# A change to a kernel

A Trainium2 kernel in Tile. Each change is traced through the code before it is run; then its result is given, and at the end why.

## The reference

~~~python
import numpy as np
import jax
import jax.numpy as jnp
def _softmax(x, axis=-1):
    return jax.nn.softmax(x, axis=axis)
def _gelu(x):
    return jax.nn.gelu(x, approximate=True)
def _silu(x):
    return jax.nn.silu(x)
def _sigmoid(x):
    return jax.nn.sigmoid(x)
def _layernorm(x, axis=-1, eps=1e-5):
    m = jnp.mean(x, axis=axis, keepdims=True)
    v = jnp.var(x, axis=axis, keepdims=True)
    return (x - m) / jnp.sqrt(v + eps)
def _scatter_add(tgt, idx, src, axis=0):
    return tgt.at[idx].add(src)
def _segment_sum(src, seg, n):
    return jax.ops.segment_sum(src, seg, n)
kernel_name = 'mk_conv_seq_d1_conv_nhwc128_f3ea0d'
def setup_inputs(seed: int = 0):
    np.random.seed(seed)
    _w = jnp.asarray
    def _rec_inputs():
        import jax
        import jax.numpy as jnp
        _gk = jax.random.key(seed)
        x = 7.22e-05 + 1 * jax.random.normal(jax.random.fold_in(_gk, 1), (2, 256, 128, 128), jnp.float32)
        return x
    x = _rec_inputs()
    def _L0_conv_setup():
        import jax, jax.numpy as jnp
        import numpy as np
        B, T, FB, C = (2, 256, 128, 128)
        H_T, H_F, BAND = (4, 4, 16)
        INNER = 4 * C
        def _ln(x, w, b, eps=1e-05):
            mu = x.mean(-1, keepdims=True)
            var = ((x - mu) ** 2).mean(-1, keepdims=True)
            return (x - mu) * jax.lax.rsqrt(var + eps) * w + b
        def _mha(x, wi, bi, wo, bo, h, mask):
            c = x.shape[-1]
            dh = c // h
            qkv = x @ wi.T + bi
            q, k, v = jnp.split(qkv, 3, axis=-1)
            split = lambda t: t.reshape(t.shape[:-1] + (h, dh)).swapaxes(-2, -3)
            q, k, v = (split(q), split(k), split(v))
            scores = jnp.einsum('...hqd,...hkd->...hqk', q, k) * (1.0 / np.sqrt(dh)) + mask
            attn = jax.nn.softmax(scores, axis=-1)
            o = jnp.einsum('...hqk,...hkd->...hqd', attn, v)
            o = o.swapaxes(-2, -3).reshape(x.shape)
            return o @ wo.T + bo
        def _causal_mask(n):
            i = jnp.arange(n)
            return jnp.where(i[:, None] >= i[None, :], 0.0, -jnp.inf).astype(jnp.float32)
        def _band_mask(n, band):
            i = jnp.arange(n)
            return jnp.where(jnp.abs(i[:, None] - i[None, :]) <= band, 0.0, -jnp.inf).astype(jnp.float32)
        key = jax.random.key(seed)
        ks = jax.random.split(key, 8)
        g = lambda k, shp: jax.random.normal(k, shp, jnp.float32) * 0.02
        return {'x': jax.random.normal(ks[0], (B, T, FB, C), jnp.float32), 'ln_t_w': jnp.ones((C,), jnp.float32), 'ln_t_b': jnp.zeros((C,), jnp.float32), 't_wi': g(ks[1], (3 * C, C)), 't_bi': jnp.zeros((3 * C,), jnp.float32), 't_wo': g(ks[2], (C, C)), 't_bo': jnp.zeros((C,), jnp.float32), 'ln_f_w': jnp.ones((C,), jnp.float32), 'ln_f_b': jnp.zeros((C,), jnp.float32), 'f_wi': g(ks[3], (3 * C, C)), 'f_bi': jnp.zeros((3 * C,), jnp.float32), 'f_wo': g(ks[4], (C, C)), 'f_bo': jnp.zeros((C,), jnp.float32), 'ln_n_w': jnp.ones((C,), jnp.float32), 'ln_n_b': jnp.zeros((C,), jnp.float32), 'w1': g(ks[5], (INNER, C)), 'b1': jnp.zeros((INNER,), jnp.float32), 'w2': g(ks[6], (C, INNER)), 'b2': jnp.zeros((C,), jnp.float32)}
    _L0_conv_all = _L0_conv_setup()
    _L0_conv_in = {k: v for k, v in _L0_conv_all.items() if k in ('ln_t_w', 'ln_t_b', 't_wi', 't_bi', 't_wo', 't_bo', 'ln_f_w', 'ln_f_b', 'f_wi', 'f_bi', 'f_wo', 'f_bo', 'ln_n_w', 'ln_n_b', 'w1', 'b1', 'w2', 'b2', )}
    del _L0_conv_all
    return {
        "x": x,
        "L0_conv_ln_t_w": _L0_conv_in["ln_t_w"],
        "L0_conv_ln_t_b": _L0_conv_in["ln_t_b"],
        "L0_conv_t_wi": _L0_conv_in["t_wi"],
        "L0_conv_t_bi": _L0_conv_in["t_bi"],
        "L0_conv_t_wo": _L0_conv_in["t_wo"],
        "L0_conv_t_bo": _L0_conv_in["t_bo"],
        "L0_conv_ln_f_w": _L0_conv_in["ln_f_w"],
        "L0_conv_ln_f_b": _L0_conv_in["ln_f_b"],
        "L0_conv_f_wi": _L0_conv_in["f_wi"],
        "L0_conv_f_bi": _L0_conv_in["f_bi"],
        "L0_conv_f_wo": _L0_conv_in["f_wo"],
        "L0_conv_f_bo": _L0_conv_in["f_bo"],
        "L0_conv_ln_n_w": _L0_conv_in["ln_n_w"],
        "L0_conv_ln_n_b": _L0_conv_in["ln_n_b"],
        "L0_conv_w1": _L0_conv_in["w1"],
        "L0_conv_b1": _L0_conv_in["b1"],
        "L0_conv_w2": _L0_conv_in["w2"],
        "L0_conv_b2": _L0_conv_in["b2"],
    }
def reference(x, L0_conv_ln_t_w, L0_conv_ln_t_b, L0_conv_t_wi, L0_conv_t_bi, L0_conv_t_wo, L0_conv_t_bo, L0_conv_ln_f_w, L0_conv_ln_f_b, L0_conv_f_wi, L0_conv_f_bi, L0_conv_f_wo, L0_conv_f_bo, L0_conv_ln_n_w, L0_conv_ln_n_b, L0_conv_w1, L0_conv_b1, L0_conv_w2, L0_conv_b2):
    import jax
    import jax.numpy as jnp
    def _L0_conv_ref(x, ln_t_w, ln_t_b, t_wi, t_bi, t_wo, t_bo, ln_f_w, ln_f_b, f_wi, f_bi, f_wo, f_bo, ln_n_w, ln_n_b, w1, b1, w2, b2):
        import jax, jax.numpy as jnp
        import numpy as np
        B, T, FB, C = (2, 256, 128, 128)
        H_T, H_F, BAND = (4, 4, 16)
        INNER = 4 * C
        def _ln(x, w, b, eps=1e-05):
            mu = x.mean(-1, keepdims=True)
            var = ((x - mu) ** 2).mean(-1, keepdims=True)
            return (x - mu) * jax.lax.rsqrt(var + eps) * w + b
        def _mha(x, wi, bi, wo, bo, h, mask):
            c = x.shape[-1]
            dh = c // h
            qkv = x @ wi.T + bi
            q, k, v = jnp.split(qkv, 3, axis=-1)
            split = lambda t: t.reshape(t.shape[:-1] + (h, dh)).swapaxes(-2, -3)
            q, k, v = (split(q), split(k), split(v))
            scores = jnp.einsum('...hqd,...hkd->...hqk', q, k) * (1.0 / np.sqrt(dh)) + mask
            attn = jax.nn.softmax(scores, axis=-1)
            o = jnp.einsum('...hqk,...hkd->...hqd', attn, v)
            o = o.swapaxes(-2, -3).reshape(x.shape)
            return o @ wo.T + bo
        def _causal_mask(n):
            i = jnp.arange(n)
            return jnp.where(i[:, None] >= i[None, :], 0.0, -jnp.inf).astype(jnp.float32)
        def _band_mask(n, band):
            i = jnp.arange(n)
            return jnp.where(jnp.abs(i[:, None] - i[None, :]) <= band, 0.0, -jnp.inf).astype(jnp.float32)
        cm = _causal_mask(x.shape[1])
        bm = _band_mask(x.shape[2], BAND)
        xt = _ln(x, ln_t_w, ln_t_b).transpose(0, 2, 1, 3)
        x = x + _mha(xt, t_wi, t_bi, t_wo, t_bo, H_T, cm).transpose(0, 2, 1, 3)
        xf = _ln(x, ln_f_w, ln_f_b)
        x = x + _mha(xf, f_wi, f_bi, f_wo, f_bo, H_F, bm)
        xn = _ln(x, ln_n_w, ln_n_b)
        h = jax.nn.gelu(xn @ w1.T + b1, approximate=False)
        x = x + (h @ w2.T + b2)
        return x
    def _gn(v, G=32, eps=1e-5):
        B_, H_, W_, C_ = v.shape
        g = v.reshape(B_, H_, W_, G, C_ // G)
        m = jnp.mean(g, axis=(1, 2, 4), keepdims=True)
        s = jnp.var(g, axis=(1, 2, 4), keepdims=True)
        return ((g - m) / jnp.sqrt(s + eps)).reshape(v.shape)
    def _ln_c(v, eps=1e-6):
        m = jnp.mean(v, axis=-1, keepdims=True)
        s = jnp.var(v, axis=-1, keepdims=True)
        return (v - m) / jnp.sqrt(s + eps)
    def _ln_t(v, eps=1e-5):
        m = jnp.mean(v, axis=-1, keepdims=True)
        s = jnp.var(v, axis=-1, keepdims=True)
        return (v - m) / jnp.sqrt(s + eps)
    def _to_tokens(v):
        B_, H_, W_, C_ = v.shape
        return v.reshape(B_, H_ * W_, C_)
    def _from_tokens(t, like):
        return t.reshape(like.shape)
    x = _L0_conv_ref(x, L0_conv_ln_t_w, L0_conv_ln_t_b, L0_conv_t_wi, L0_conv_t_bi, L0_conv_t_wo, L0_conv_t_bo, L0_conv_ln_f_w, L0_conv_ln_f_b, L0_conv_f_wi, L0_conv_f_bi, L0_conv_f_wo, L0_conv_f_bo, L0_conv_ln_n_w, L0_conv_ln_n_b, L0_conv_w1, L0_conv_b1, L0_conv_w2, L0_conv_b2)
    return x
~~~

## The kernel

This version passes the check below. Parts that the changes do not touch are left out, as marked.

~~~python
import math
from contextlib import ExitStack
from functools import partial
import concourse.bass as bass
import concourse.tile as tile
from concourse import mybir
from concourse.masks import make_identity
from concourse._compat import with_exitstack
F32 = mybir.dt.float32
BF16 = mybir.dt.bfloat16
I32 = mybir.dt.int32
AF = mybir.ActivationFunctionType
# ... lines 13 to 16 left out
P = 128
H = 4
D = 32
BAND = 16
EPS = 1e-5
NEG = -1e38
NT = 4
GA = 8
GB = 16
RUN = 32
SAFE = 30.0
LIMIT = 60.0
BANK = 512
HALF = P // 2
LARGE = 1e20
EXP_SET = "natural_log_exp_and_others"
class Consts:
    pass
def load_constants(ctx, tc, x, t_wiT, t_woT, f_wiT, f_woT, w1T, w2T, cols, rows):
    nc = tc.nc
    B, T, FB, C = x.shape
    k = Consts()
    k.NI = w1T.shape[1] // P
    const = ctx.enter_context(tc.tile_pool(name="const", bufs=1))
    k.const = const
    k.cols = const.tile([P, 16], F32, name="cols_sb")
# ... lines 43 to 47 left out
    for i in range(NT):
        f = i // (T // P) * NT
        nc.sync.dma_start(k.x0[rows_of(i)], BoundedPath.of_times(x[0], i, slice(f, f + NT)))
# ... lines 51 to 55 left out
    k.woT = (weight(t_woT, C, "t_woT_sb"), weight(f_woT, C, "f_woT_sb"))
    k.w1T = weight(w1T, k.NI * P, "w1T_sb")
    k.w2T = const.tile([P, k.NI, C], F32, name="w2T_sb")
# ... lines 59 to 63 left out
    dram = ctx.enter_context(tc.tile_pool(name="dram", bufs=1, space=DRAM))
    k.x1 = [dram.tile([T, FB, C], F32, name=f"x1_{b}") for b in range(B)]
    return k
def shifted_path(tc, k, x, out):
    nc = tc.nc
    B, T, FB, C = x.shape
    NI = k.NI
    NC_T = T // P
    scale = 1.0 / math.sqrt(D)
    with ExitStack() as ctx:
        gconst = ctx.enter_context(tc.tile_pool(name="gconst", bufs=1))
        xpool = ctx.enter_context(tc.tile_pool(name="gx", bufs=3))
        work = ctx.enter_context(tc.tile_pool(name="gwork", bufs=3))
        small = ctx.enter_context(tc.tile_pool(name="gsmall", bufs=6))
        ps_s = ctx.enter_context(tc.tile_pool(name="gps_s", bufs=2, space=PSUM))
        ps = ctx.enter_context(tc.tile_pool(name="gps", bufs=4, space=PSUM))
# ... lines 80 to 96 left out
        for i in (2, 7):
            t = gconst.tile([P, 1], F32, name=f"bqs{i}")
            nc.vector.tensor_scalar_mul(t, k.cols[:, i : i + 1], scale)
            bqs.append(t)
        def col(i):
            return k.cols[:, i : i + 1]
        def norm_transposed(src, w_col, b_col):
            stats = small.tile([P, NT, 6], F32, name="stats")
            mv = small.tile([P, NT, 2], F32, name="mv")
# ... lines 106 to 108 left out
            rstd = small.tile([P, NT], F32, name="rstd")
            nc.gpsimd.tensor_scalar(rstd, mv[:, :, 1], EPS, None, ALU.add)
            nc.gpsimd.tensor_tensor(rstd, rstd, k.mhalf, ALU.pow)
            xh = work.tile([P, NT, C], F32, name="xh")
            xp = ps.tile([P, NT * P], F32, name="xp", tag="ps")
            for i in range(NT):
                nc.vector.tensor_scalar(
                    xh[:, i, :], src(i), mv[:, i, 0:1], rstd[:, i : i + 1], ALU.subtract, ALU.mult
                )
                nc.tensor.transpose(xp[:, i * P : (i + 1) * P], xh[:, i, :], k.ident)
            xnT = work.tile([P, NT * P], F32, name="xnT")
            nc.scalar.activation(xnT, xp, AF.Identity, bias=col(b_col), scale=col(w_col))
            return xnT
        def attention(src, dst, which, banks, mask, exp_after):
            c0 = 5 * which
            xnT = norm_transposed(src, c0, c0 + 1)
            wi, wo = k.wiT[which], k.woT[which]
            qp = ps.tile([P, NT * P], F32, name="qp", tag="ps")
            nc.tensor.matmul(qp, wi[:, 0:C], xnT, start=True, stop=True)
            qT = work.tile([P, NT * P], F32, name="qT")
            nc.scalar.activation(qT, qp, AF.Identity, bias=bqs[which], scale=scale)
            kp = ps.tile([P, NT * P], F32, name="kp", tag="ps")
            nc.tensor.matmul(kp, wi[:, C : 2 * C], xnT, start=True, stop=True)
            kT = work.tile([P, NT * P], F32, name="kT")
            nc.scalar.activation(kT, kp, AF.Identity, bias=col(c0 + 3), scale=1.0)
            vp = ps.tile([P, NT, C], F32, name="vp", tag="ps")
            for i in range(NT):
                nc.tensor.matmul(
                    vp[:, i], xnT[:, i * P : (i + 1) * P], wi[:, 2 * C : 3 * C], start=True, stop=True
                )
            v = work.tile([P, NT, C], F32, name="v")
            nc.vector.tensor_copy(v, vp)
            pT = {}
            for bi, (rows_, _) in enumerate(banks):
                nb = sum(len(ks) for _, _, ks in rows_)
                nr = len(rows_)
                for hp in range(H // 2):
# ... lines 146 to 222 left out
            oT = work.tile([P, NT * P], F32, name="oT")
            nc.scalar.activation(oT, op, AF.Identity, bias=col(c0 + 4), scale=1.0)
            yp = ps.tile([P, NT, C], F32, name="yp", tag="ps")
# ... lines 226 to 242 left out
        for b in range(B):
            xv = x[b].rearrange("(o p) f c -> p o f c", p=P)
            x1v = k.x1[b].rearrange("(o p) f c -> p o f c", p=P)
            for f0 in range(0, FB, GA):
# ... lines 247 to 249 left out
                for g in range(0, GA, seq_per):
                    cur = xt[:, g : g + seq_per].rearrange("p f o c -> p (f o) c")
                    rd = work.tile([P, NT, C], F32, name="rd")
                    nc.gpsimd.tensor_tensor(
                        rd, cur, k.rows[:, 0:1, :].to_broadcast([P, NT, C]), ALU.add
# ... lines 255 to 262 left out
        for b in range(B):
            x1v = k.x1[b].rearrange("t f c -> f t c")
            outv = out[b].rearrange("t f c -> f t c")
            for t0 in range(0, T, GB):
                xt = xpool.tile([P, GB, C], F32, name="xb", tag="x")
                nc.sync.dma_start(xt, x1v[:, t0 : t0 + GB, :])
                x2 = xpool.tile([P, GB, C], F32, name="x2", tag="x2", bufs=2)
                nc.gpsimd.tensor_tensor(
                    x2, xt, k.rows[:, 1:2, :].to_broadcast([P, GB, C]), ALU.add
# ... lines 272 to 278 left out
                for g in range(0, GB, NT):
                    cur = x2[:, g : g + NT, :]
                    xnT = norm_transposed(lambda i: cur[:, i, :], 10, 11)
                    hT = work.tile([P, NI, NT * P], F32, name="hT", bufs=2)
                    for j in range(NI):
                        hp_ = ps.tile([P, NT * P], F32, name="hp", tag="ps")
                        nc.tensor.matmul(hp_, k.w1T[:, j * P : (j + 1) * P], xnT, start=True, stop=True)
                        e = nc.scalar.activation(hT[:, j, :], hp_, AF.Gelu, bias=col(12 + j), scale=1.0)
                        order_act(e, after)
                        last_gelu[0] = e.ins
                    res = work.tile([P, NT, C], F32, name="res")
                    nc.gpsimd.tensor_tensor(
                        res, cur, k.rows[:, 2:3, :].to_broadcast([P, NT, C]), ALU.add
                    )
                    zp = ps.tile([P, NT, C], F32, name="zp", tag="ps")
                    for i in range(NT):
                        for j in range(NI):
                            nc.tensor.matmul(
                                zp[:, i], hT[:, j, i * P : (i + 1) * P], k.w2T[:, j, :],
                                start=(j == 0), stop=(j == NI - 1),
                            )
                    nc.vector.tensor_tensor(res, zp, res, ALU.add)
                    nc.sync.dma_start(outv[:, t0 + g : t0 + g + NT, :], res)
def fold(tc, k):
    nc = tc.nc
    const = k.const
    C = P
    scale = 1.0 / math.sqrt(D)
# ... lines 307 to 309 left out
    k.ones = const.tile([P, P], F32, name="ones")
    nc.vector.memset(k.ones, 1.0)
    k.wf, k.bq = [], []
    tests = const.tile([P, 6], F32, name="tests")
    with tc.tile_pool(name="foldp", bufs=2) as fp, tc.tile_pool(name="foldps", bufs=1, space=PSUM) as pp:
# ... lines 315 to 318 left out
        for a in range(2):
            c0 = 5 * a
            wf = const.tile([P, 3 * C], F32, name=f"wf{a}")
            vector.tensor_scalar(wf[:, 0:C], k.wiT[a][:, 0:C], col(c0), scale, ALU.mult, ALU.mult)
            vector.tensor_scalar(wf[:, C : 3 * C], k.wiT[a][:, C : 3 * C], col(c0), None, ALU.mult)
            bq = const.tile([P, 1], F32, name=f"bq{a}")
            vector.tensor_scalar(bq, bp[:, a : a + 1], col(c0 + 2), scale, ALU.add, ALU.mult)
            k.wf.append(wf)
            k.bq.append(bq)
        brs = []
        for a in range(2):
# ... lines 330 to 332 left out
            scalar.copy(br, brp)
            brs.append(br)
        for a in range(2):
            wf, wo = k.wf[a], k.woT[a]
            br = brs[a]
            gk = pp.tile([P, P], F32, name="gk", tag=f"gk{a}")
            tensor.matmul(gk, wf[:, C : 2 * C], wf[:, C : 2 * C], start=True, stop=True)
            gq = pp.tile([P, P], F32, name="gq", tag=f"gq{a}")
            tensor.matmul(gq, wf[:, 0:C], wf[:, 0:C], start=True, stop=False)
            tensor.matmul(gq, br, br, start=False, stop=True)
            gs = fp.tile([P, P], F32, name="gs")
            scalar.copy(gs, gk)
            vector.tensor_tensor(gs, gq, gs, ALU.mult)
            for h in range(H):
                r = rows_of(h)
                vector.tensor_reduce(tests[r, 3 * a : 3 * a + 1], gs[r, r], AX.X, ALU.add)
            for j, w in ((1, wf[:, 2 * C : 3 * C]), (2, wo)):
# ... lines 350 to 352 left out
        tensor.matmul(tp, k.ones, tests, start=True, stop=True)
# ... lines 354 to 358 left out
            vector.tensor_scalar(
                ok[:, 3 * a + 1 : 3 * a + 3], tp[:, 3 * a + 1 : 3 * a + 3], LARGE, None, ALU.is_le
            )
        allok = fp.tile([P, 1], F32, name="allok")
        vector.tensor_reduce(allok, ok, AX.X, ALU.min)
        flag = const.tile([P, 1], I32, name="flag")
        vector.tensor_copy(flag, allok)
# ... lines 366 to 371 stand in the diff
    four = None
    def __init__(self, path, src, dst, before=None, store=None):
        self.path, self.src, self.dst = path, src, dst
        self.before, self.store = before, store
    def load(self):
        if self.before is not None:
            self.before()
    def bias(self):
        pass
    def statistics(self):
        path, vector = self.path, self.path.vector
        self.mv = self.means()
        stats = path.small.tile([P, NT, 6], F32, name="stats")
# ... lines 385 to 388 left out
    def means(self):
        if self.four is None:
            return self.path.small.tile([P, NT, 2], F32, name="mv", bufs=16)
        if self is self.four.groups[0]:
            self.four.mv = self.path.small.tile([P, NT * NT, 2], F32, name="mvs", bufs=3)
        return self.four.part(self.four.mv, self)
    def root(self):
        path, gpsimd = self.path, self.path.gpsimd
        self.rstd = path.small.tile([P, NT], F32, name="rstd", bufs=16)
        gpsimd.tensor_scalar(self.rstd, self.mv[:, :, 1], EPS, None, ALU.add)
        gpsimd.tensor_tensor(self.rstd, self.rstd, path.k.mhalf, ALU.pow)
    def root_by_scalar(self, to=None):
        path, n = self.path, self.mv.shape[1]
        ln = path.small.tile([P, n], F32, name=f"lnv{n}")
        path.scalar.activation(ln, self.mv[:, :, 1], AF.Ln, bias=path.eps)
        self.root0 = path.small.tile([P, n], F32, name="root0") if to is None else to
        path.scalar.activation(self.root0, ln, AF.Exp, scale=-0.5)
    def root_in_bank(self):
        path = self.path
        self.root_by_scalar(path.ps[path.banks["b2"]][:, 0 : self.mv.shape[1]])
    def refine(self):
        path, vector, y, n = self.path, self.path.vector, self.root0, self.mv.shape[1]
        t = path.small.tile([P, n], F32, name=f"vy{n}")
        vector.scalar_tensor_tensor(t, self.mv[:, :, 1], EPS, y, ALU.add, ALU.mult)
        vector.scalar_tensor_tensor(t, t, -0.5, y, ALU.mult, ALU.mult)
        self.rstd = path.small.tile([P, n], F32, name="rstd" if n == NT else "rstds", bufs=16 if n == NT else 3)
        vector.scalar_tensor_tensor(self.rstd, t, 1.5, y, ALU.add, ALU.mult)
    def normalize(self):
        path, vector = self.path, self.path.vector
        row = D + 1
        run = 5 * row
        xh = path.work.tile([P, NT * run], F32, name="xh", bufs=2)
        self.xh = xh.rearrange("p (t c w) -> p c t w", t=NT, w=row)[:, 0:H, :, 0:D]
        for i in range(NT):
            a = i == NT - 1
            to = i * run - a * row
            vector.tensor_scalar(
                xh[:, to : to + run].rearrange("p (c w) -> p c w", w=row)[:, :, 0:D], self.src(i, a * D),
                self.mv[:, i, 0:1], self.rstd[:, i : i + 1], ALU.subtract, ALU.mult,
            )
    def turn(self):
        path = self.path
        z = path.work.tile([P, H, P], F32, name="z", bufs=2)
        path.vector.transpose(
            z.rearrange("p c (t q) -> p c t q", q=D), self.xh
        )
        self.turned = path.dram.tile([H, D, NT, P], F32, name="turned")
        for i in range(NT):
            path.sync.dma_start(self.turned[:, :, i, :].rearrange("c a x -> a c x"), z[rows_of(i)])
    def fetch(self):
        path = self.path
        self.xnT = path.work.tile([P, NT * P], F32, name="xnT")
        path.sync.dma_start(self.xnT, self.turned.rearrange("c a i x -> (c a) (i x)"))
    def first_half(self):
        pass
    def first_function(self):
        pass
    def first_mask(self):
        pass
    def second_half(self):
        pass
    def second_function(self):
        pass
    def second_mask(self):
        pass
    def queries_keys(self):
        pass
    def take_query(self):
        pass
    def take_key(self):
        pass
    def values(self):
        pass
    def take_values(self):
# ... lines 463 to 470 stand in the diff
        pass
    def finish(self):
        pass
class Four(Group):
    def __init__(self, path, groups):
        self.path, self.groups = path, groups
        for group in groups:
# ... lines 478 to 481 left out
    def refine(self):
        super().refine()
        for group in self.groups:
            group.rstd = self.part(self.rstd, group)
class Attention(Group):
    which = None
    swapped = ()
    place = {}
    def bias(self):
        self.path.gpsimd.tensor_tensor(
            self.dst(), self.src(), self.path.k.orow[self.which].unsqueeze(1).to_broadcast([P, NT, P]), ALU.add
        )
    def queries_keys(self):
        path = self.path
        wf = path.k.wf[self.which]
        self.qp = path.bank([P, NT * P], "qp", self.place.get("qp", path.held.pop("qp", None)))
        product(path, self.qp, wf[:, 0:P], self.xnT)
        self.kp = path.bank([P, NT * P], "kp", self.place.get("kp"))
        product(path, self.kp, wf[:, P : 2 * P], self.xnT)
    def take_query(self):
        path = self.path
        self.qT = path.work.tile([P, NT * P], F32, name="qT")
        path.scalar.activation(self.qT, self.qp, AF.Identity, bias=path.k.bq[self.which], scale=1.0)
    def take_key(self):
        path = self.path
        self.kT = path.work.tile([P, NT * P], F32, name="kT")
        path.scalar.copy(self.kT, self.kp)
    def values(self):
        path = self.path
        wv = path.k.wf[self.which][:, 2 * P : 3 * P]
        self.vp = path.bank([P, NT, P], "vp", self.place.get("vp"))
# ... lines 513 to 549 stand in the diff
            self.store()
def rows_of(h):
    return slice(h * D, (h + 1) * D)
def product(path, out, weights, x, start=True, stop=True, turn=0):
    for c in range(P // D):
        path.tensor.matmul(out[rows_of(c)], weights[:, rows_of((c + turn) % NT)], x, start=start, stop=stop)
class OverTime(Attention):
    which = 0
    swapped = (1, 3)
    early, late = (1, 2), (0, 3)
    def values(self):
        path = self.path
        wv = path.k.wf[self.which][:, 2 * P : 3 * P]
        self.vp = [path.bank([P, 2, P], "vp", self.place.get(f"vp{s}")) for s in range(2)]
        for i in range(NT):
            product(
                path, self.vp[i // 2][:, i % 2], self.xnT[:, i * P : (i + 1) * P], wv, turn=2 if i in self.swapped else 0
# ... lines 567 to 582 stand in the diff
        self.path.tensor.matmul(
            self.s0[h][e : e + HALF, s, e:], self.kT[r, a + e : a + e + HALF], self.qT[r, a + e : a + 2 * P],
            start=True, stop=True,
        )
    def second_scores(self, h, s, e):
        r, a, q = rows_of(h), (2 * s + 1) * P, P - HALF - e
        self.path.tensor.matmul(
            self.s1[h][e : e + HALF, s, q:], self.kT[r, a + q : a + q + HALF], self.qT[r, a + q : a + P],
            start=True, stop=True,
        )
    def first_weights(self, heads):
        for h in heads:
# ... lines 595 to 601 stand in the diff
            out=blk, in_=blk, compare_op=ALU.is_ge, fill=path.zero, base=base,
            pattern=[[0, 2], [0, H], [1, blk.shape[-1]]], channel_multiplier=-1,
        )
# ... lines 605 to 633 stand in the diff
""".split()
def time_scores(old, new):
    if new is not None:
        new.first_tiles()
    if old is not None:
        old.second_tiles()
    for kind, h, s, e in TIME_ORDER:
        if kind == "s" and old is not None:
            old.second_scores(int(h), int(s), int(e) * HALF)
        if kind == "f" and new is not None:
            new.first_scores(int(h), int(s), int(e) * HALF)
class OverBands(Attention):
    which = 1
    follow = ("yp",)
    by_vector = 1
    def scores(self, heads):
        path = self.path
        self.sp = {h: path.bank([P, NT * P], "sp") for h in heads}
        for i in range(NT):
            for e in range(2):
                keys = slice(e * HALF, (e + 1) * HALF)
                a = i * P + e * (HALF - BAND)
                q = slice(a, a + HALF + BAND)
                for h in heads:
                    r = rows_of(h)
                    path.tensor.matmul(
                        self.sp[h][keys, q], self.kT[r, i * P + e * HALF : i * P + (e + 1) * HALF], self.qT[r, q],
                        start=True, stop=True,
                    )
    def first_function(self):
        path = self.path
        for h in range(H - self.by_vector, H):
            sp = self.sp[h].rearrange("p (i q) -> p i q", i=NT)
            path.vector.scalar_tensor_tensor(
                sp, sp, LIMIT, path.band.unsqueeze(1).to_broadcast([P, NT, P]), ALU.min, ALU.add
            )
        for h in range(H):
            path.scalar.activation(self.p[:, h].rearrange("p i q -> p (i q)"), self.sp[h], AF.Exp)
    def first_mask(self):
        path = self.path
        for h in range(H - self.by_vector):
            blk = self.p[:, h]
            for s in (1, -1):
                path.gpsimd.affine_select(
                    out=blk, in_=blk, compare_op=ALU.is_ge, fill=path.zero, base=BAND,
                    pattern=[[0, NT], [-s, P]], channel_multiplier=s,
                )
# ... lines 681 to 701 stand in the diff
        path.gpsimd.tensor_tensor(
            self.dst(), self.src(), path.k.rows[:, 2:3, :].to_broadcast([P, NT, P]), ALU.add
        )
    def hidden(self, js):
        path = self.path
        for j in js:
            self.hp[j] = path.bank([P, NT * P], "hp")
            product(path, self.hp[j], path.k.w1f[:, j * P : (j + 1) * P], self.xnT)
    def gelus(self, js):
        path = self.path
        for j in js:
            path.scalar.activation(
                by_rows(self.hT[:, j, :]), by_tile(self.hp[j]), AF.Gelu,
                bias=path.k.b1[:, j : j + 1], scale=1.0,
            )
    def first_half(self):
        self.hp = {}
        self.hT = self.path.work.tile([P, self.path.k.NI, NT * P], F32, name="hT", tag="h", bufs=2)
# ... lines 720 to 726 left out
    def weigh(self):
        path, NI = self.path, self.path.k.NI
        self.zp = path.bank([P, NT, P], "zp")
        for i in range(NT):
            for j in range(NI):
                product(
                    path, self.zp[:, i], self.hT[:, j, i * P : (i + 1) * P], path.k.w2T[:, j, :],
                    start=(j == 0), stop=(j == NI - 1),
                )
    def divide(self):
        self.path.vector.tensor_tensor(self.dst(), self.zp, self.dst(), ALU.add)
# ... lines 738 to 746 left out
class BoundedPath:
    def __init__(self, ctx, tc, k):
        self.tc, self.nc, self.k = tc, tc.nc, k
        self.xpool = ctx.enter_context(tc.tile_pool(name="xpool", bufs=3))
        self.work = ctx.enter_context(tc.tile_pool(name="work", bufs=3))
        self.small = ctx.enter_context(tc.tile_pool(name="small", bufs=6))
        ps = ctx.enter_context(tc.tile_pool(name="ps", bufs=1, space=PSUM))
        self.ps = [ps.tile([P, BANK], F32, name=f"bank{i}", tag=f"bank{i}") for i in range(8)]
        self.next_bank = 0
        self.inputs = 0
        self.held = {}
        self.banks = dict(zip(("a1", "a2", "b0", "b3", "a0", "a3", "b1", "b2"), range(8)))
        self.tensor, self.vector = InOrder(tc, tc.nc.tensor), InOrder(tc, tc.nc.vector)
        self.scalar, self.gpsimd = InOrder(tc, tc.nc.scalar), InOrder(tc, tc.nc.gpsimd)
        self.sync = InOrder(tc, tc.nc.sync)
        self.dram = ctx.enter_context(tc.tile_pool(name="turns", bufs=3, space=DRAM))
        self.zero = 0.0
# ... lines 764 to 769 stand in the diff
            tc.nc.gpsimd.affine_select(
# ... lines 771 to 776 stand in the diff
    def bank(self, shape, name, i=None):
        flat = self.ps[self.turn_of_bank() if i is None else i][:, 0 : math.prod(shape[1:])]
        if len(shape) == 2:
            return flat
        names = "abc"[: len(shape) - 1]
        sizes = dict(zip(names, shape[1:]))
        return flat.rearrange(f"p ({' '.join(names)}) -> p {' '.join(names)}", **sizes)
    @staticmethod
    def of_times(ap, i, f):
        o = ap.shape[0] // P
        return ap.rearrange("(o t q) f c -> o q t f c", o=o, q=D)[i % o][:, :, f]
    @staticmethod
    def of_bands(ap, a, n):
        return ap[a : a + n].rearrange("t (m q) c -> q (t m) c", q=D)
    def quad(self, held, name, bufs):
        held[name] = self.xpool.tile([P, NT, NT, P], F32, name=name, tag=name, bufs=bufs)
    def input_quad(self, held):
        self.inputs += 1
        if self.inputs % 5 == 0:
            held["x"] = self.k.x0
        else:
            self.quad(held, "x", 4)
    @staticmethod
    def longer(quad, i, a):
        return quad.rearrange("p s t c -> p (s t c)")[:, i * P - a : (i + 1) * P + D - a]
    def groups(self, x, out):
        nc, k = self.nc, self.k
        B, T, FB, C = x.shape
        NC_T = T // P
        for b in range(B):
            for f0 in range(0, FB, GA):
                held = {}
                def load(g, f0=f0, b=b, held=held):
                    if b == f0 == 0:
                        held["x"] = k.x0
                        return
                    if g == 0:
                        self.input_quad(held)
                    f = f0 + g // NC_T * NT
                    self.sync.dma_start(held["x"][rows_of(g)], self.of_times(x[b], g, slice(f, f + NT)))
                def store(g, f0=f0, b=b, held=held):
                    for i in range(NT if g % 2 else 0):
                        f = f0 + i // NC_T * NT + g
                        self.sync.dma_start(
                            self.of_times(k.x1[b], i, slice(f - 1, f + 1)), held["res"][rows_of(i), :, g - 1 : g + 1]
                        )
                def part(name, g, i=None, a=0, held=held):
                    if name == "res" and name not in held:
                        self.quad(held, "res", 2)
                    if i is not None:
                        return self.longer(held[name], i * NT + g, a)
                    return held[name][:, :, g]
                for g in range(NT):
                    yield OverTime(self, partial(part, "x", g), partial(part, "res", g), partial(load, g), partial(store, g))
        for b in range(B):
            for r0 in range(0, T, RUN):
                run = []
                for t0 in range(r0, r0 + RUN, GB):
                    held = {}
                    def load(g, t0=t0, b=b, held=held):
                        if g == 0:
                            self.input_quad(held)
                            self.quad(held, "x2", 2 * RUN // GB)
                        self.sync.dma_start(
                            held["x"][rows_of(g)].rearrange("q g t c -> q (g t) c"),
                            self.of_bands(k.x1[b], t0 + NT * g, NT),
                        )
                    def store(g, t0=t0, b=b, held=held):
                        for i in range(NT if g % 2 else 0):
                            self.sync.dma_start(
                                self.of_bands(out[b], t0 + NT * i + g - 1, 2),
                                held["res"][rows_of(i), g - 1 : g + 1].rearrange("q g t c -> q (g t) c"),
                            )
                    def part(name, g, i=None, a=0, held=held):
                        if name == "res" and name not in held:
                            self.quad(held, "res", 2)
                        if i is not None:
                            return self.longer(held[name], g * NT + i, a)
                        return held[name][:, g]
                    run += [(g, part, load, store) for g in range(NT)]
                for g, part, load, _ in run:
                    yield OverBands(self, partial(part, "x", g), partial(part, "x2", g), partial(load, g))
                for g, part, _, store in run:
                    yield FeedForward(self, partial(part, "x2", g), partial(part, "res", g), None, partial(store, g))
    def fold_rest(self):
        k, tensor, vector, scalar = self.k, self.tensor, self.vector, self.scalar
# ... lines 863 to 878 stand in the diff
            tensor.matmul(op, orow, k.woT[a], start=True, stop=True)
            vector.tensor_tensor(orow, op, k.rows[:, a, :], ALU.add)
            k.orow.append(orow)
        b1p = self.bank([P, k.NI], "b1p")
        for j in range(k.NI):
            tensor.matmul(b1p[:, j : j + 1], k.w1T[:, j * P : (j + 1) * P], col(11), start=True, stop=True)
        k.b1 = self.once.tile([P, k.NI], F32, name="b1")
        vector.tensor_tensor(k.b1, b1p, k.cols[:, 12 : 12 + k.NI], ALU.add)
        k.w1f = self.once.tile([P, k.NI * P], F32, name="w1f")
        scalar.activation(k.w1f, k.w1T, AF.Copy, scale=col(10))
    def warm(self):
        for _ in range(8):
            bank = self.bank([P, 3 * P], "warm")
            self.tensor.matmul(bank, self.k.ones, self.k.wf[0], start=True, stop=True)
    def run(self, x, out):
        groups = list(self.groups(x, out))
        def do(n, *names):
            if 0 <= n < len(groups):
                for name in names:
                    getattr(groups[n], name)()
        def at(n, kind):
            return 0 <= n < len(groups) and isinstance(groups[n], kind)
        def do_at(n, kind, *names):
            if at(n, kind):
                do(n, *names)
        for i in range(len(groups) - 2):
            if at(i, OverBands) and at(i + 2, OverBands):
                groups[i].follow = ("yp", "qp")
# ... lines 907 to 911 left out
        for n in range(-12, len(groups) + 2):
            feeds = [at(n - 2 + i, FeedForward) for i in range(5)]
            bands = [at(n - 2 + i, OverBands) for i in range(5)]
            turn = feeds[2] and bands[1]
            old, new = (groups[i] if at(i, OverTime) else None for i in (n, n + 1))
# ... lines 917 to 919 left out
            do(n, "first_half", "first_function", "first_mask")
            if n >= 0:
                if n + 5 < 3 * NT:
                    do(n + 5, "statistics")
                if n + 2 * NT in times:
                    do(n + 2 * NT, "statistics")
            if old is not None or new is not None:
                time_scores(old, new)
                b = self.banks
                Attention.place = dict(yp=b["b0"], rp=b["b3"], op=b["a1"], qp=b["a2"], kp=b["b1"], vp0=b["b0"], vp1=b["b2"])
            else:
                Attention.place = {}
            if old is not None:
                old.second_weights(old.late)
                do(n - 2, "output")
            if new is not None:
                new.first_weights(new.early[:1])
# ... lines 937 to 944 stand in the diff
                if n + 5 < 3 * NT:
                    do(n + 5, "root_in_bank")
                if n + 2 * NT in fours:
                    fours[n + 2 * NT].root_in_bank()
            if turn:
                do(n, "second_half", "second_function")
            do_at(n + 3, OverTime, "fetch")
            do_at(n + 2, (OverBands, FeedForward), "fetch")
            for i in (2 * n + 12, 2 * n + 13) if n < 2 else (n + 14,):
                if i >= NT:
                    do(i, "load")
            if n < -8:
                do(n + 12, "load")
            do_at(n + 3, (OverBands, FeedForward), "normalize", "turn")
            do_at(n + 4, OverTime, "normalize", "turn")
            if old is not None:
                do(n - 2, "finish")
            if n >= 0:
                if n + 5 < 3 * NT:
                    do(n + 5, "refine")
                if n + 2 * NT in fours:
                    fours[n + 2 * NT].refine()
            if n < 0:
                do(n + 5, "statistics")
            if not bands[2] and not turn:
                do_at(n + 5, FeedForward, "statistics")
            if n == -4:
# ... lines 972 to 978 stand in the diff
                do(n - 2, "output", "finish")
            do(n - 1, "divide")
            if bands[2] or turn:
                do_at(n + 5, FeedForward, "statistics")
            if not turn:
                do(n, "second_half", "second_function")
            if n in run0:
                do(n, "bias")
            if not bands[2] and old is None:
# ... lines 988 to 991 left out
                if not turn:
# ... lines 993 to 998 left out
            if new is not None:
                new.mask_first()
            if not bands[2] and not turn and old is None:
                do(n - 2, "output", "finish")
            do_at(n + 2, OverTime, "values", "take_values")
            do_at(n + 1, OverBands, "values", "take_values")
            if old is not None or new is not None:
                b = self.banks
                self.banks = dict(
# ... lines 1008 to 1013 left out
def conv_seq_kernel(
# ... lines 1015 to 1021 left out
    w1T: bass.AP,
# ... lines 1023 to 1026 left out
):
    k = load_constants(ctx, tc, x, t_wiT, t_woT, f_wiT, f_woT, w1T, w2T, cols, rows)
# ... lines 1029 to 1033 left out
def kernel(**inputs):
# ... lines 1035 to 1038 left out
    C = a["x"].shape[-1]
# ... lines 1040 to 1043 left out
    arrays = {
# ... lines 1045 to 1049 left out
        "w1T": a["w1"].T,
# ... lines 1051 to 1056 left out
    args = [
        nc.dram_tensor(k, v.shape, mybir.dt.from_np(v.dtype), kind="ExternalInput").ap()
        for k, v in arrays.items()
    ]
    args.append(nc.dram_tensor("out", a["x"].shape, F32, kind="ExternalOutput").ap())
# ... lines 1062 to 1065 left out
~~~

## The check

Each version is built for the chip and then run in the instruction-level simulator with its race detector on. The run must end, and the outputs must be finite and agree with the reference within bounds. A version can fail by a data race, a semaphore race, a deadlock, NaN or inf, wrong values, a read of memory that it has not written, or a refusal by the build. The simulator fills memory that was never written with NaN and refuses most reads of bytes that still belong to an earlier tile. Tile gives a tile its slot at its first write; tiles of one tag take their slots in the order in which the code first writes them, while other ready work may be reordered; a deadlock over slots is found when the kernel is built.

## Change 1, to the kernel above

~~~diff
--- before.py
+++ after.py
@@ -366,6 +366,8 @@
     return nc.values_load(flag[0:1, 0:1], min_val=0, max_val=1)
 def by_rows(t):
     return t.rearrange("p (t i q) -> p i t q", i=NT, q=D)
+def by_head(t):
+    return t.rearrange("p i (h d) -> p i h d", h=H)
 def by_tile(t):
     return t.rearrange("p (i t q) -> p i t q", i=NT, q=D)
 class Group:
@@ -463,8 +465,6 @@
         pass
     def weigh(self):
         pass
-    def invert(self):
-        pass
     def divide(self):
         pass
     def output(self):
@@ -513,37 +513,39 @@
         for i in range(NT):
             product(path, self.vp[:, i], self.xnT[:, i * P : (i + 1) * P], wv, turn=2 if i in self.swapped else 0)
     def take_values(self):
-        path = self.path
-        self.v = path.work.tile([P, NT, P], F32, name="v", bufs=4)
-        path.scalar.copy(self.v, self.vp)
-    def invert(self):
-        path = self.path
-        ln = path.work.tile([P, NT * P], F32, name="ln", bufs=2)
-        path.scalar.activation(ln, self.rp, AF.Ln)
-        self.r0 = path.work.tile([P, NT * P], F32, name="r0", bufs=2)
-        path.scalar.activation(self.r0, ln, AF.Exp, scale=-1.0)
-    def invert_exactly(self):
-        self.r0 = None
-        self.r = self.path.work.tile([P, NT * P], F32, name="ln", bufs=2)
-        self.path.vector.reciprocal(self.r, self.rp)
+        self.v = self.path.next_values()
+        self.path.scalar.copy(self.v[:, :, :, 0:D], by_head(self.vp))
+    def weigh(self):
+        path = self.path
+        self.banks = [path.bank([P, 2 * NT, D + 1], name, self.place.get(name)) for name in ("rp", "op")]
+        for half, bank in enumerate(self.banks):
+            for t in range(NT):
+                for i in range(2):
+                    blk = bank[:, 2 * t + i]
+                    terms = self.terms(2 * half + i, t)
+                    for j, (keys, weights) in enumerate(terms):
+                        for h in range(H):
+                            path.tensor.matmul(
+                                blk[rows_of(h)], weights(h), self.v[:, keys, h],
+                                start=j == 0, stop=j == len(terms) - 1,
+                            )
     def divide(self):
         path, vector = self.path, self.path.vector
-        if self.r0 is None:
-            self.oT = path.work.tile([P, NT * P], F32, name="oT", bufs=2)
-            u = path.work.tile([P, NT * P], F32, name="u", bufs=2)
-            vector.tensor_tensor(by_rows(u), by_tile(self.op), by_tile(self.r), ALU.mult)
-            vector.tensor_scalar(self.oT, u, -1.0, None, ALU.mult)
-            return
-        vector.tensor_tensor(self.rp, self.rp, self.r0, ALU.mult)
-        u = path.work.tile([P, NT * P], F32, name="u", bufs=2)
-        vector.scalar_tensor_tensor(u, self.rp, 2.0, self.r0, ALU.subtract, ALU.mult)
+        o = path.work.tile([P, NT, NT, D], F32, name="o", bufs=2)
+        for half, bank in enumerate(self.banks):
+            r = path.small.tile([P, 2 * NT], F32, name="r")
+            vector.reciprocal(r, bank[:, :, D])
+            vector.tensor_tensor(
+                o[:, :, 2 * half : 2 * half + 2].rearrange("p t i d -> p t (i d)"),
+                bank[:, :, 0:D].rearrange("p (t i) d -> p t i d", i=2), r.rearrange("p (t i) -> p t i", i=2).unsqueeze(3).to_broadcast([P, NT, 2, D]), ALU.mult,
+            )
         self.oT = path.work.tile([P, NT * P], F32, name="oT", bufs=2)
-        vector.tensor_tensor(by_rows(self.oT), by_tile(self.op), by_tile(u), ALU.mult)
+        vector.transpose(self.oT, o.rearrange("p t i d -> p (t i d)"))
     def output(self):
         path = self.path
         self.yp = path.bank([P, NT, P], "yp", self.place.get("yp", path.held.pop("yp", None)))
         for i in range(NT):
-            product(path, self.yp[:, i], self.oT[:, i * P : (i + 1) * P], path.k.wn[self.which])
+            product(path, self.yp[:, i], self.oT[:, i * P : (i + 1) * P], path.k.woT[self.which])
     def finish(self):
         self.path.vector.tensor_tensor(self.dst(), self.yp, self.dst(), ALU.add)
         if self.store is not None:
@@ -567,16 +569,22 @@
             )
     def take_values(self):
         path = self.path
-        self.v = path.work.tile([P, NT, P], F32, name="v", bufs=4)
+        self.v = path.next_values()
         for s in range(2):
-            path.scalar.copy(self.v[:, 2 * s : 2 * s + 2], self.vp[s])
+            path.scalar.copy(self.v[:, 2 * s : 2 * s + 2, :, 0:D], by_head(self.vp[s]))
+    def terms(self, i, t):
+        s, q = i // 2, slice(i % 2 * P + t * D, i % 2 * P + (t + 1) * D)
+        terms = [(2 * s, lambda h: self.p0[:, s, h, q])]
+        if i % 2:
+            terms.append((i, lambda h: self.p1[:, s, h, t * D : (t + 1) * D]))
+        return terms
     def first_tiles(self):
         path = self.path
         self.p0 = path.work.tile([P, 2, H, 2 * P], F32, name="p0", tag="p", bufs=3)
         self.s0 = {h: path.bank([P, 2, 2 * P], "sp", path.banks[f"a{h}"]) for h in range(H)}
     def second_tiles(self):
         path = self.path
-        self.p1 = path.work.tile([P, 2, H, 2, P], F32, name="p1", tag="h", bufs=2)
+        self.p1 = path.work.tile([P, 2, H, P], F32, name="p1", tag="h", bufs=2)
         self.s1 = {h: path.bank([P, 2, P], "sp", path.banks[f"b{h}"]) for h in range(H)}
     def first_scores(self, h, s, e):
         r, a = rows_of(h), 2 * s * P
@@ -595,7 +603,7 @@
             self.path.scalar.activation(self.p0[:, :, h], self.s0[h], AF.Exp)
     def second_weights(self, heads):
         for h in heads:
-            self.path.scalar.activation(self.p1[:, :, h, 0], self.s1[h], AF.Exp)
+            self.path.scalar.activation(self.p1[:, :, h], self.s1[h], AF.Exp)
     def mask(self, blk, base=0):
         path = self.path
         path.gpsimd.affine_select(
@@ -605,29 +613,8 @@
     def mask_first(self):
         self.mask(self.p0[:, :, :, 0:P])
     def mask_second(self):
-        self.mask(self.p1[0:HALF, :, :, 0], -HALF)
-        self.mask(self.p1[HALF:P, :, :, 0, 0:HALF])
-    def add(self, s):
-        self.path.gpsimd.tensor_tensor(self.p1[:, s, :, 1], self.p1[:, s, :, 0], self.p0[:, s, :, P : 2 * P], ALU.add)
-    def weigh(self):
-        path, v = self.path, self.v
-        rp = path.bank([P, 2, 2, P], "rp", self.place.get("rp"))
-        for n in range(2):
-            for h in range(H):
-                w = self.p1[:, :, h, 1] if n else self.p0[:, :, h, 0:P]
-                path.tensor.matmul(rp[rows_of(h), :, n], path.k.ones[:, 0:D], w, start=True, stop=True)
-        op = path.bank([P, 2, 2 * P], "op", self.place.get("op"))
-        for s in range(2):
-            for h in range(H):
-                r = rows_of(h)
-                path.tensor.matmul(op[r, s, :], v[:, 2 * s, r], self.p0[:, s, h], start=True, stop=False)
-            for h in range(H):
-                r = rows_of(h)
-                path.tensor.matmul(
-                    op[r, s, P : 2 * P], v[:, 2 * s + 1, r], self.p1[:, s, h, 0], start=False, stop=True
-                )
-        self.op = op.rearrange("p s q -> p (s q)")
-        self.rp = rp.rearrange("p s n q -> p (s n q)")
+        self.mask(self.p1[0:HALF], -HALF)
+        self.mask(self.p1[HALF:P, :, :, 0:HALF])
 TIME_ORDER = """
     s310 s301 s011 s000 s300 s010 s001 f110 f201 f200 f111 f301 f101 f310 f000 f211
     f210 f100 f001 s111 f010 s311 s201 f300 f311 s211 f011 s100 s210 s101 s110 s200
@@ -681,21 +668,11 @@
     def first_half(self):
         self.p = self.path.work.tile([P, H, NT, P], F32, name="pf", tag="p", bufs=3)
         self.scores(range(H))
+    def terms(self, i, t):
+        return [(i, lambda h: self.p[:, h, i, t * D : (t + 1) * D])]
     def weigh(self):
-        path = self.path
-        path.held = {name: path.turn_of_bank() for name in self.follow}
-        self.rp = path.bank([P, NT * P], "rp")
-        for h in range(H):
-            path.tensor.matmul(
-                self.rp[rows_of(h), :], path.k.ones[:, 0:D], self.p[:, h].rearrange("p i q -> p (i q)"),
-                start=True, stop=True,
-            )
-        self.op = path.bank([P, NT * P], "op")
-        for i in range(NT):
-            c = slice(i * P, (i + 1) * P)
-            for h in range(H):
-                r = rows_of(h)
-                path.tensor.matmul(self.op[r, c], self.v[:, i, r], self.p[:, h, i, :], start=True, stop=True)
+        self.path.held = {name: self.path.turn_of_bank() for name in self.follow}
+        super().weigh()
 class FeedForward(Group):
     def bias(self):
         path = self.path
@@ -764,6 +741,9 @@
         self.once = once = ctx.enter_context(tc.tile_pool(name="once", bufs=1))
         self.eps = once.tile([P, 1], F32, name="eps")
         tc.nc.vector.memset(self.eps, EPS)
+        self.all_values = [once.tile([P, NT, H, D + 1], F32, name=f"v{i}") for i in range(4)]
+        for v in self.all_values:
+            tc.nc.gpsimd.memset(v[:, :, :, D], 1.0)
         self.band = once.tile([P, P], F32, name="band")
         tc.nc.gpsimd.memset(self.band, 0.0)
         for s in (1, -1):
@@ -771,6 +751,9 @@
                 out=self.band, in_=self.band, compare_op=ALU.is_ge, fill=-1e30, base=BAND,
                 pattern=[[-s, P]], channel_multiplier=s,
             )
+    def next_values(self):
+        self.all_values = self.all_values[1:] + self.all_values[:1]
+        return self.all_values[-1]
     def turn_of_bank(self):
         i, self.next_bank = self.next_bank, (self.next_bank + 1) % 8
         return i
@@ -863,16 +846,13 @@
         C = P
         def col(i):
             return k.cols[:, i : i + 1]
-        k.wn, k.orow = [], []
+        k.orow = []
         for a in range(2):
             c0 = 5 * a
             bp = self.bank([P, 1], "bp")
             tensor.matmul(bp, k.wiT[a][:, 2 * C : 3 * C], col(c0 + 1), start=True, stop=True)
             bv = self.small.tile([P, 1], F32, name="bv")
             scalar.activation(bv, bp, AF.Identity, bias=col(c0 + 4))
-            wn = self.once.tile([P, C], F32, name=f"wn{a}")
-            scalar.mul(wn, k.woT[a], -1.0)
-            k.wn.append(wn)
             orow = self.once.tile([P, C], F32, name=f"orow{a}")
             scalar.activation(orow, k.ones, AF.Copy, scale=bv)
             op = self.bank([P, C], "op")
@@ -937,8 +917,6 @@
             if old is not None:
                 old.second_weights(old.early)
                 old.mask_second()
-                old.add(0)
-                old.add(1)
             if new is not None:
                 new.first_weights(new.early[1:])
             if n >= 0:
@@ -972,7 +950,6 @@
                 self.fold_rest()
                 self.warm()
             do(n - 1, "weigh")
-            do(n - 1, "invert_exactly" if turn else "invert")
             if new is not None:
                 new.first_weights(new.late)
             if bands[2] or turn:
~~~

### Trace

1. The diff, hunk by hunk.
   - `by_head` views the last axis as `(h d)`. `Group.invert` goes.
   - `Attention.take_values` copies into a rotating [P,4,4,33] buffer. `invert` and `invert_exactly` go. A shared `weigh` fills two banks of [P,8,33]. `divide` takes reciprocals, multiplies and transposes. `output` uses `k.woT`.
   - `OverTime`: `take_values` changes, `terms` is new, `p1` shrinks to [P,2,H,P], and `add` and the old `weigh` go.
   - `OverBands`: `terms` is new and `weigh` defers to the parent.
   - `BoundedPath`: four `once` tiles have column D set to 1.0, and `next_values` is added.
   - `fold_rest` drops `wn`. `run` drops the `add` and `invert` calls.

2. Is the new product legal? `path.tensor.matmul(blk[rows_of(h)], weights(h), self.v[:, keys, h]` has a stationary operand of [128 keys, 32 queries] and a moving one of [128,33]. The output is 32 partitions by 33 columns, at start partition 0, 32, 64 or 96. A bank holds 8*33 = 264 words, below 512.

3. Does a start flag destroy an open sum? The Trainium skill's PSUM page says `first_mm` clears bits over the bank and the quadrants written. For t=0, i=1, the j=0 matmuls of heads 0 to 3 start in four different quadrants, then the j=1 matmuls add in the same four. No start lands in quadrant h between that head's j=0 and j=1. The next block's start comes after the sum is finished.

4. Are the terms right? First trip, half 0, t=0, i=0: keys 0 with `p0[:, 0, h, 0:32]`. A middle trip, half 0, t=2, i=1: `p0[:, 0, h, 192:224]` with v tile 0, then `p1[:, 0, h, 64:96]` with v tile 1. Last, half 1, t=3, i=1: `p0[:, 1, h, 224:256]` and v tile 2, then `p1[:, 1, h, 96:128]` and v tile 3. The rotated keys of tiles 1 and 3 match `second_scores`, whose rows 0 to 63 hold keys 64 to 127. Column 32 is the sum, because `memset(v[:, :, :, D], 1.0)` writes it and the copies touch only `0:D`.

5. Layout of `oT`. `o` has columns `(t i d)` and partitions (h,q). The 32x32 block transpose gives partition (h,d) and column t*128 + i*32 + q. The removed `by_rows(self.oT)` wrote `(t i q)`, the same order. The sign: the old oT held +o/r on `invert_exactly` (u, then times -1) and, on the other path, u = (rp*r0-2)*r0, about -1/rp. The two removed branches look opposed.

6. Correcting that doubt: in the exact branch u was +o/r and was multiplied by -1, so oT was -o/r. Both old branches were negative and `wn = -woT`. The new pair is positive with `woT`, so the product agrees. `orow` still uses `k.woT` directly.

7. Operands of `divide`. The multiply has one PSUM input (`bank`) and one SBUF input (`r`). Output [P,4,64] faces inputs [P,4,2,32]: 256 elements per partition each, in the same order. The Trainium skill does not say whether the builder compares dims; this stays a modest build risk. The Vector reads of PSUM and the SBUF-to-SBUF transpose are otherwise plain.

8. Buffers and space. Four value tiles take 4*2112 = 8448 bytes against the former 4*2048. `ln`, `r0` and `u` leave (12 KiB), `o` adds 4 KiB, and `wn` leaves. The four-deep rotation equals the former `bufs=4`, and Tile tracks the reuse. `p1` shares tag "h" with the larger `hT`.

9. Waits and banks. `rp` is `b3` and `op` is `a1`, as before. `second_weights` and `first_weights(new.early)` (heads 1 and 2) are issued before `do(n - 1, "weigh")`, so both score banks have been read in the traced order, and Tile orders same-bank access. With `add` gone, `mask_second` remains ahead of the p1 reads.

10. What is left in those banks? The old `divide` ran `vector.tensor_tensor(self.rp, self.rp, self.r0, ALU.mult)`, which overwrote the sums in PSUM with values near 1. That write is gone. Raw sums now remain at columns 33k+32, that is 32, 65, 98, 131, 164, 197, 230, 263. With weights of scale 0.02, scores are small, so each sum is close to its count of causal keys. Block k=2t+i covers queries i*128+32t onward: k=3 gives about 161 to 192, k=4 about 65 to 96, k=7 about 225 to 256.

11. Does anything read those cells before a rewrite? In a middle time iteration the eight banks serve as `a0..a3` and `b0..b3`. The permutation is left out, but both cases can be tried.
    - As an `a` bank: `self.s0[h][e : e + HALF, s, e:]` leaves rows 64 to 127, columns 0:64 and 256:320 unwritten. Column 263 lies there.
    - As a `b` bank: `self.s1[h][e : e + HALF, s, q:]` with e=0, q=64 leaves rows 0 to 63, columns 0:64 and 128:192 unwritten. Columns 131 and 164 lie there.
    
    The printed place map puts no other write in `b3` or `a1` after `weigh`.

12. What follows? `activation(self.p0[:, :, h], self.s0[h], AF.Exp)` and its p1 twin read the whole tile, stale cells included. exp(161) or exp(225) exceeds fp32 (the limit is near exp(88.7)), so inf is written into p0 or p1. `mask_first` and `mask_second` then select 0 there, so the inf would not reach the weights. The old stale values, ratios near 1 and unnormalised op of a few units, stayed finite.

13. Other places. The stale cells are not unwritten memory: `warm` covers columns 0:384 of every bank. `OverBands` has the same exposure on the heads that `LIMIT` does not clamp. The FeedForward methods and the `held` order are untouched.

14. Weighing. Arithmetic, accumulation, layout and waits close. The certain new fact is an infinity from Exp over leftover sums, in an intermediate tile, early in the time phase. The check counts inf on the way; if only outputs were tested, the masks would hide it. The shape mismatch in step 7 is a lesser risk at the build. The forecast is a non-finite intermediate.

Verdict before the run: it produces NaN or inf (chance of passing: 40 in 100).

### Result

The version produced NaN or inf.

~~~text
NonfiniteError: dt.float32@bank6_201_set:[[512, 128], [1, 512]]_acted has 64 nonfinite elements, 0.09765625%
~~~

## Trying a fix

Steps 10 to 12 found it. Of bank6's 128*512 elements, 64 (0.09765625%) are nonfinite: rows 64 to 127 of column 263, where step 10's leftover sums, about 225 to 256, meet Exp. A repair must shrink the leftovers in `divide`, after `reciprocal` and before the bank's reuse.

~~~diff
--- before.py
+++ after.py
@@ -536,4 +536,5 @@
             r = path.small.tile([P, 2 * NT], F32, name="r")
             vector.reciprocal(r, bank[:, :, D])
+            vector.tensor_tensor(bank[:, :, D], bank[:, :, D], r, ALU.mult)
             vector.tensor_tensor(
                 o[:, :, 2 * half : 2 * half + 2].rearrange("p t i d -> p t (i d)"),
~~~

Each sum times its reciprocal leaves about 1 in all eight sum columns of both banks, for both attention classes, so Exp over leftovers is finite. The output multiply reads `r` and columns `0:D`, which stay untouched. The new instruction has one PSUM input and one SBUF input and needs no space. Unnormalised outputs remain at a few units, as before. The main risk is a later fault that the early stop hid. Chance of passing: 86 in 100.

The patched version read memory that it had not written, or went out of bounds.

~~~text
RuntimeError: Attempt to read data for psum tensor bank7_202 (id: 16) accessed memory that's partially uninitialized
~~~

### A second try, on top of the first

The first fault appears gone: Exp's infinity is no longer reported, and a hidden fault shows. The message names bank7 but neither reader nor cells. `warm` writes only columns 0:384 of each bank. Formerly `rp` and `op` filled all 512; the change's `[P, 2 * NT, D + 1]` banks stop at 264, so a bank used only for these and the 256-column `vp` or `s1` never gets columns 384:512. The likely reader is `OverBands.first_function`: the last tile's scores there skip rows 0 to 63 of columns 464:512 and rows 64 to 127 of columns 384:432, yet it reads all 512. Which roles bank7 held rests on left-out lines. A repair must initialise every bank completely; `warm` already visits all eight, and `k.w1T` supplies 512 finite columns.

~~~diff
--- before.py
+++ after.py
@@ -870,6 +870,6 @@
     def warm(self):
         for _ in range(8):
-            bank = self.bank([P, 3 * P], "warm")
-            self.tensor.matmul(bank, self.k.ones, self.k.wf[0], start=True, stop=True)
+            bank = self.bank([P, BANK], "warm")
+            self.tensor.matmul(bank, self.k.ones, self.k.w1T, start=True, stop=True)
     def run(self, x, out):
         groups = list(self.groups(x, out))
~~~

Eight consecutive turns visit all eight banks, and each matmul now writes 128 partitions by 512 columns, exactly one bank, so no cell stays unwritten. `k.w1T` has 4*128 columns and is already read by `fold_rest`; its column sums are small and finite. No attention product is open at n = -4, and no space is added. What remains is a later numerical fault in the band phase, though leftover sums there are now near 1. Chance of passing: 86 in 100.

The patched version passed the check.

The pass confirms the two hunks together. The runs do not name bank7's reader. The second try adds only columns 384:512 to what `warm` writes, and among the printed reads only those of the band scores take in cells there that their own matmuls skip; which roles bank7 held rests on left-out lines. "No attention product is open at n = -4" agrees with the printed lines, where `do_at(n + 3, OverTime, "fetch")` gives group 0 its `xnT` only at n = -3. Both sentences of the tries that say "A repair must" are too strict: only the cells that a later instruction reads need a written value, and one whose Exp is finite where `LIMIT` does not clamp it before Exp. The patch cures both faults: sums are divided to about 1, and `warm` writes whole banks. It gives up no part of the change; it adds one Vector instruction per bank in each `divide` and 128 columns to each matmul of `warm`. Exp still reads the cells that its matmuls skip, as it did before the change; they now hold written values whose Exp is finite. The patched version was not run on a chip.

## Why change 1 failed

The code and the check decide this: Exp also reads cells that its matmuls skip and the masks discard later, and an inf on the way counts as failure. Before the change, `self.rp, self.rp, self.r0` had already reduced the sums. On a chip the masks fill these cells with zero by the code, so likely only the checker objects to the inf; not run there.

The second rule is the check's own: a Vector or Exp instruction that reads the scores in a PSUM bank may read only cells already written, even where a mask discards them. The old full-width products could protect a bank there.

The trace in hindsight. Steps 10 to 12 decided the first fault. The message settles which case of step 11 was reported: the 512-wide read of an `a` bank. A `b` bank is read as [P,2,128], 256 columns.

Step 5's doubt, "The two removed branches look opposed", with its +o/r for `invert_exactly`, was false, as step 6 already showed: both give -o/r, matched by `wn = -woT`.

Step 13 saw `warm` stop at column 384 and named `OverBands`, but it called the stale cells "not unwritten memory" without testing the columns beyond that. This holds for the cells of step 11, all below 320, and not for the last tile of the band scores. The first try's run showed an unwritten read.

The build doubt of step 7 is settled, because the program was built and run; the patched version keeps those lines.

To carry over. When a change leaves a new quantity in a reused PSUM bank, find later activations that read cells their matmuls skip. Put the largest leftover through the function, even where a mask discards the result afterwards. When a product becomes narrower, check also that something else still writes those columns it no longer reaches that a later instruction reads.
